# Graph network with five aggregation layers, layer norm and four dense phases

A Trainium2 kernel in raw Bass, and a series of changes to it. Each change is traced through the code, then its result is given.

The kernel builds a dense adjacency and per-node edge sums from an edge list, then runs five graph layers, a layer norm and four dense phases over it. sp issues most of the plain loads and stores, pool the indirect gathers, pe the matmuls and transposes into PSUM banks, act and dve most of the elementwise work between them. The build walks 7 chunks of 7 steps with 4 windows each: dve and act write one-hot rings, pe multiplies them into `bank(0)` to `bank(3)` and adds edge sums into `bank(4)`, and act, or dve in the slow pass, copies the sums to `es_out`. Later stages split each row group into a high and a low half-precision part in `parts` and take the node rows in 5 groups or 7 chunks. Every order between queues is an explicit semaphore count; thresholds with `START1`, `START16` or `GWIN` include counts given in advance, and `link` makes dve wait for its own last instruction.

## The inputs

The reference program's inputs, by name, type and shape:

~~~text
x: float32 [3125, 256]
src: int32 [53125]
dst: int32 [53125]
edge_attr_4: float32 [53125, 4]
L0_gnn_mlp_w: float32 [5, 512, 256]
L0_gnn_mlp_b: float32 [5, 256]
L0_gnn_ew1: float32 [5, 1, 128]
L0_gnn_ew2: float32 [5, 3, 128]
L0_gnn_bn_g: float32 [5, 256]
L0_gnn_bn_b: float32 [5, 256]
L1_gnn_W: float32 [256, 256]
L1_gnn_b: float32 [256]
L2_gnn_W1: float32 [256, 256]
L2_gnn_b1: float32 [256]
L2_gnn_W2: float32 [256, 256]
L2_gnn_b2: float32 [256]
L3_gnn_W: float32 [256, 256]
L3_gnn_b: float32 [256]
~~~

## The kernel

This version passes the check below. Parts that the changes do not touch are left out, as marked.

~~~python
import concourse.bass as bass
from concourse import mybir
from contextlib import ExitStack
P = 128
N = 3125
F = 256
E = 53125
LAYERS = 5
EPS = 1e-5
NB = -(-N // P)
NR = NB * P
TAIL = N - (NB - 1) * P
CH = 7
CW = 448
NPAD = CH * CW
LASTW = N - (CH - 1) * CW
SUBS = 4
SW = CW // SUBS
GB = 5
NG = NB // GB
GW = GB * P
GSLOT = [1, 1, 1, 0, 1]
CF = NB * CW
EC = -(-E // P)
ELAST = E - (P - 1) * EC
EB = 8
HB = 4
SB = 16
HALF1 = 7
EH = 2 * SB * HALF1
WD = 16
NW = NPAD // WD
NWH = [P, NW - P]
KW = 3
NK = KW * NW
COPIES = 8
FLD = 5
ROWE = P * FLD
CPR = 1 + EC + 4
GAP = CPR * P - EC * P - WD
ROUNDS = -(-E // (KW * P))
TURNS = NG + 1
GWIN = 4
CSTEP = CW // (WD * GWIN)
STEPS = CH * CSTEP
HC = NB * WD
START1, START2, START16 = 1, 2, 16
S_BN = 256.0
S_LN = 2048.0
S_TAB = 4096.0
INPUTS = ["x", "src", "dst", "edge_attr_4", "L0_gnn_mlp_w", "L0_gnn_mlp_b", "L0_gnn_ew1", "L0_gnn_ew2",
# ... lines 52 to 54 left out
    def __init__(self, eng, sem):
        self.eng, self.sem, self.n = eng, sem, 0
    def __call__(self, ins):
        ins.then_inc(self.sem, 1)
        self.n = self.n + 1
        self.eng.wait_ge(self.sem, self.n)
def build(nc, x, src, dst, attr, mlp_w, mlp_b, ew1, ew2, bn_g, bn_b, w_1, b_1, w_21, b_21, w_22, b_22,
          w_3, b_3, out):
    f32, f16, bf16, i32 = mybir.dt.float32, mybir.dt.float16, mybir.dt.bfloat16, mybir.dt.int32
    ALU = mybir.AluOpType
    ACT = mybir.ActivationFunctionType
    AX = mybir.AxisListType
    ds = bass.ds
    def flat(ap, offset, dims):
        return bass.AP(ap.tensor, offset, dims)
    ctx = ExitStack()
    with ctx:
        def sb(name, shape, dt):
            return ctx.enter_context(nc.sbuf_tensor(name, shape, dt))
        def sem(name):
            return ctx.enter_context(nc.semaphore(name))
        def dram(name, shape, dt):
            return nc.dram_tensor(name, shape, dt).ap()
# ... lines 78 to 91 left out
        def cut(base, at, n, dt=f32):
            v = base[:, at:at + n]
            return v if dt == f32 else v.bitcast(dt)
# ... lines 95 to 176 left out
        ps = ctx.enter_context(nc.psum_tensor("ps", [P, 8 * 512], f32))
        def bank(i, n=1):
            return ps[:, 512 * i:512 * (i + n)]
        acc = [[bank(2 * t + h)[:, 0:CW] for h in range(2)] for t in range(2)]
        lin = bank(4, 2)
        lin_h = [bank(4)[:, 0:CW], bank(5)[:, 0:CW]]
        lin_s = lin.rearrange("p (s f) -> p s f", f=F)
        turn_ps = [bank(6 + t)[0:SW, 0:GW // 2].bitcast(f16) for t in range(2)]
        ptr = [bank(2 + 3 * t, 3)[:, 0:GB * F] for t in range(2)]
        def adj_chunk(c):
            return adj[:, ds(c * CF, CF)].rearrange("p (b n) -> p b n", n=CW)
        (consts_i, consts, zeros_set, padded, attr_loaded, act_step, dist_ready, onehot_act, keys_ready, table_step, zero_stored, edges_loaded, fields_done, slo_stored, slo_loaded,
         hist_ready, hist_used, deg_done, root_in, root_out, onehot_t, tab_ready, sel_ready, sel_used,
         table_done, table_stored, part_ready, starts_ready, idx_ready, rows_stored,
         built, flag_ready, captured, cap_summed, adj_stored, adj_restored, dout_part, dout_ready, dout_stored,
         rows_loaded, dve_step, es_zeroed, vec_step, pad_step, settled, es_free, adj_turned, adj_turned_out, turn_even, turn_odd) = [sem(n) for n in (
             "consts_i consts zeros_set padded attr_loaded act_step dist_ready onehot_act keys_ready table_step zero_stored edges_loaded fields_done slo_stored slo_loaded "
             "hist_ready hist_used deg_done root_in root_out onehot_t tab_ready sel_ready sel_used "
             "table_done table_stored part_ready starts_ready idx_ready rows_stored "
             "built flag_ready captured cap_summed adj_stored adj_restored dout_part dout_ready dout_stored "
             "rows_loaded dve_step es_zeroed vec_step pad_step settled es_free adj_turned adj_turned_out turn_even turn_odd").split()]
        def settle(eng):
            eng.sem_inc(settled, 1)
        class Build:
            def __init__(self, way):
                self.gathered = sem(f"gathered_{way}")
                self.turned = sem(f"turned_{way}")
                self.turned_used = sem(f"turned_used_{way}")
                self.ring_ready = sem(f"ring_ready_{way}")
                self.ring_used = sem(f"ring_used_{way}")
                self.sums_done = sem(f"sums_done_{way}")
                self.win_kept = sem(f"win_kept_{way}")
                self.sums_kept = sem(f"sums_kept_{way}")
                self.es_stored = sem(f"es_stored_{way}")
# ... lines 211 to 223 left out
        def _(pool):
            nc.gpsimd.iota(iot_i, pattern=[[1, HC]], base=0, channel_multiplier=0).then_inc(consts_i, 1)
            nc.gpsimd.iota(pidx_i[:, :], pattern=[[0, 1]], base=0, channel_multiplier=1).then_inc(consts_i, 1)
            nc.gpsimd.memset(zeros, 0.0).then_inc(zeros_set, 1)
            def gather(b, base):
                for h in range(2):
                    for k in range(KW):
                        nc.gpsimd.indirect_dma_start(
                            win[h][0:NWH[h], k * ROWE:(k + 1) * ROWE], None, table,
                            bass.IndirectOffsetOnAxis(ap=idx[0:NWH[h], h * KW + k:h * KW + k + 1], axis=0),
                        ).then_inc(b.gathered, 16)
            pool.wait_ge(idx_ready, 1)
            pool.wait_ge(table_stored, 16 * (3 * COPIES + 1))
            gather(fast, 0)
            pool.wait_ge(flag_ready, 1)
            general = pool.value_load(flag[0:1, 0:1], min_val=0, max_val=1)
            with pool.If(general):
                pool.wait_ge(es_zeroed, 16 * CH)
                with pool.Fori(0, ROUNDS) as r:
                    pool.wait_ge(idx_ready, r + 2)
                    settle(pool)
                    gather(slow, r)
                    with pool.Fori(0, CH) as c:
                        pool.wait_ge(slow.sums_kept, START1 + (r * CH + c + 1))
                        pool.dma_start(edge_sum[:, ds(c * CW, CW)], es_out[0:12, :],
                                       accum_op=ALU.add).then_inc(slow.es_stored, 16)
                        pool.wait_ge(slow.es_stored, 16 * (r * CH + c + 1))
                        pool.sem_inc(es_free, 1)
            with pool.Else():
                pool.nop()
            def eye(c, b, at, p0, w):
                v = adj_chunk(c)[:, ds(b, 1), at:at + w].rearrange("p b n -> p (b n)")
                return nc.gpsimd.tensor_tensor(v, v, ident_h[:, p0:p0 + w], ALU.add)
            def eyes(c, j, t):
                if t == 0:
                    at = [(0, 0, P), (P, 0, P), (2 * P, 0, P), (3 * P, 0, CW - 3 * P)]
                    bs = [7 * j, 7 * j + 1, 7 * j + 2, 7 * j + 3]
                else:
                    at = [(0, 64, 64), (64, 0, P), (192, 0, P), (320, 0, P)]
                    bs = [7 * j + 3, 7 * j + 4, 7 * j + 5, 7 * j + 6]
                pool.wait_ge(op_loaded, 16 * (CH + c + 1))
                for b, (a, p0, w) in zip(bs, at):
                    last = eye(c, b, a, p0, w)
                last.then_inc(eye_added, 1)
# ... lines 268 to 272 left out
        def _(sp):
# ... lines 274 to 279 left out
            sp.wait_ge(padded, 2)
            sp.dma_start(att[0:P - 1, :, :], attr[0:full, :].rearrange("(p e) k -> p e k", e=EC)).then_inc(attr_loaded, 16)
            sp.dma_start(att[P - 1:P, 0:ELAST, :], attr[full:E, :].rearrange("(p e) k -> p e k", p=1)).then_inc(attr_loaded, 16)
            sp.wait_ge(zeros_set, 1)
            sp.wait_ge(fields_done, 1)
# ... lines 285 to 302 left out
            for t, row in enumerate((dinv_row, dinv2_row)):
                sp.dma_start(row.rearrange("(b p) -> p b", p=P), degs[:, 5, t, :], allow_slow_non_contiguous=True).then_inc(rows_stored, 16)
            sp.dma_start(table[0:1, :], sent[0:1, 0:P, :].rearrange("p e k -> p (e k)")).then_inc(table_stored, 16)
            for j in range(COPIES):
                at = (j * CPR * P + P - WD * j + P * EC) * FLD
                sp.dma_start(flat(table, at, [[GAP * FLD, 1], [1, GAP * FLD]]),
                             sent[0:1, :, :].rearrange("p e k -> p (e k)")).then_inc(table_stored, 16)
            for half, (lo, hi) in enumerate(((0, EH), (EH, EC))):
                sp.wait_ge(table_done, half + 1)
                for j in range(COPIES):
                    at = (j * CPR * P + P - WD * j + lo) * FLD
                    sp.dma_start(flat(table, at, [[EC * FLD, P], [1, (hi - lo) * FLD]]),
                                 tab[:, lo:hi, :].rearrange("p e k -> p (e k)")).then_inc(table_stored, 16)
            def store_adj(c, done):
                sp.dma_start(adj_dram[:, c * CW:(c + 1) * CW].rearrange("(b p) n -> p b n", p=P),
                             adj_chunk(c)).then_inc(done, 16)
            for c in range(CH):
                sp.wait_ge(fast.sums_kept, START1 + c + 1)
                sp.dma_start(edge_sum[:, c * CW:(c + 1) * CW], es_out[0:12, :]).then_inc(fast.es_stored, 16)
                sp.wait_ge(fast.win_kept, GWIN + (c + 1) * CSTEP * GWIN)
# ... lines 323 to 325 left out
            with sp.If(general):
                sp.wait_ge(fast.es_stored, START16 + 16 * CH)
                sp.wait_ge(zeros_set, 2)
                for c in range(CH):
                    sp.dma_start(edge_sum[:, c * CW:(c + 1) * CW], es_out[0:12, :]).then_inc(es_zeroed, 16)
                sp.wait_ge(built, 1)
                sp.wait_ge(adj_stored, 16 * CH)
# ... lines 333 to 360 left out
            def load_weights(l):
                sp.wait_ge(lin_done, START1 + CH * l + 1)
                sp.dma_start(wl, mlp_w[ds(l, 1), :, :].rearrange("l (k p) n -> p (l k) n", p=P)).then_inc(w_loaded, 16)
                for i in range(3):
                    sp.dma_start(ewt[4 * i:4 * i + 3, P:F], ew2[ds(l, 1), :, :].rearrange("l k n -> (l k) n")).then_inc(w_loaded, 16)
                    sp.dma_start(ewt[4 * i + 3:4 * i + 4, 0:P], ew1[ds(l, 1), :, :].rearrange("l k n -> (l k) n")).then_inc(w_loaded, 16)
            LAST = LAYERS - 1
            sp.wait_ge(adj_stored, 16 * CH)
            def store_raw(g, c):
                sp.wait_ge(lin_evac, START2 + 2 * g + 2)
                sp.dma_start(rawT[:, :, ds(c * CW, CW)].rearrange("h p n -> p h n"), nraw).then_inc(raw_stored, 16)
            def load_reverse(c):
                if c:
                    sp.wait_ge(op_loaded, 16 * c)
                sp.dma_start(adj_chunk(c), adjT_dram[:, ds(c * CW, CW)].rearrange("(b p) n -> p b n", p=P)).then_inc(op_loaded, 16)
# ... lines 376 to 407 left out
            def load_raw_group(l, g):
                if g >= 2:
                    sp.wait_ge(turned_grp, NG * (l + 1) + g - 1)
                    if l is not LAST:
                        settle(sp)
                        sp.wait_ge(hT_stored, 16 * (NG * (l + 1) + g - 1))
                sp.dma_start(rbuf[g % 2].rearrange("p (h n) -> p h n", h=2),
                             rawT[:, :, g * GW:(g + 1) * GW].rearrange("h p n -> p h n")).then_inc(grp_loaded[g % 2], 16)
# ... lines 416 to 428 left out
            sp.wait_ge(dout_stored, 16)
            sp.dma_start(nrow[:, 2, :], dout_row[0:NPAD].rearrange("(s p) -> p s", p=SW), allow_slow_non_contiguous=True).then_inc(rows_loaded, 16)
            sp.dma_start(nrow[:, 3, :], dinv2_row[0:NPAD].rearrange("(s p) -> p s", p=SW), allow_slow_non_contiguous=True).then_inc(rows_loaded, 16)
            products(LAST)
            sp.wait_ge(stats_done, START1 + CH * LAYERS)
            def load_x_group(g):
                v = xgrp[g % 2].rearrange("p (b f) -> p b f", f=F)
                if g < NG - 1:
                    sp.dma_start(v, x[g * GW:(g + 1) * GW, :].rearrange("(b p) f -> p b f", p=P)).then_inc(x_loaded[g % 2], 16)
                else:
                    sp.wait_ge(pad_set, 2)
                    sp.dma_start(v[:, 0:GB - 1, :], x[g * GW:(NB - 1) * P, :].rearrange("(b p) f -> p b f", p=P)).then_inc(x_loaded[g % 2], 16)
                    sp.dma_start(v[0:TAIL, GB - 1, :], x[(NB - 1) * P:N, :]).then_inc(x_loaded[g % 2], 16)
# ... lines 442 to 444 left out
            for g in range(NG):
                if g + 2 < NG:
                    load_raw_group(LAST, g + 2)
                sp.wait_ge(ln_rows, g + 1)
                sp.dma_start(xs[0][g * GW:(g + 1) * GW, :].rearrange("(b p) f -> p b f", p=P),
                             xgrp[g % 2].rearrange("p (b f) -> p b f", f=F)).then_inc(x_stored, 16)
                sp.wait_ge(x_stored, 16 * (g + 1))
                if g + 2 < NG:
                    sp.wait_ge(parts_hi, NG * LAYERS + g + 1)
                    sp.wait_ge(parts_lo, NG * LAYERS + g + 1)
                    load_x_group(g + 2)
            def load_rows(ph, g):
                sp.dma_start(rbuf[GSLOT[g]].rearrange("p (b f) -> p b f", f=F),
                             xs[ph][g * GW:(g + 1) * GW, :].rearrange("(b p) f -> p b f", p=P)).then_inc(grp_loaded[GSLOT[g]], 16)
            def rows_cut(ph, g):
                sp.wait_ge(parts_hi, NG * (LAYERS + ph) + g + 1)
                sp.wait_ge(parts_lo, NG * (LAYERS + ph) + g + 1)
            def load_operator(ph, c):
                sp.wait_ge(spmm_done, START2 + 2 * (CH * (LAYERS + ph) + c) + 2)
                op = adj_dram if ph == 0 else adjT_dram
                sp.dma_start(adj_chunk(c), op[:, ds(c * CW, CW)].rearrange("(b p) n -> p b n", p=P)).then_inc(op_loaded, 16)
                sp.wait_ge(op_loaded, 16 * (CH * (1 if ph == 0 else 2) + c + 1))
                settle(sp)
            for ph, (w, b) in enumerate(((w_1, b_1), (w_21, b_21), (w_22, b_22), (w_3, b_3))):
                base = CH * (LAYERS + ph)
                if ph:
                    sp.wait_ge(x_stored, 16 * (NG + CH * ph))
                    load_rows(ph, 3)
                    rows_cut(ph, 2)
                    load_rows(ph, 4)
                else:
                    rows_cut(ph, NG - 1)
                sp.wait_ge(lin_done, START1 + base + 1)
                if ph:
                    sp.wait_ge(y_ready, CH * ph)
                sp.dma_start(wt if ph == 3 else wd, w.rearrange("(h p) n -> p h n", p=P)).then_inc(bias_loaded, 16)
                sp.dma_start(bias[0:SW, :], flat(b, 0, [[0, SW], [1, F]])).then_inc(bias_loaded, 16)
                rows_cut(ph, NG - 1)
                def load_x(c, t, ph=ph):
                    sp.dma_start(rbuf[t][0:SW, 0:SUBS * F].rearrange("p (s f) -> p s f", f=F),
                                 xs[ph][ds(c * CW, CW), :].rearrange("(s p) f -> p s f", p=SW)).then_inc(xr_loaded[t], 16)
                def store_y(c, t, ph=ph, base=base):
                    sp.wait_ge(y_ready, CH * ph + c + 1)
                    v = rbuf[t][0:SW, 0:SUBS * F].rearrange("p (s f) -> p s f", f=F)
                    if ph < 3:
                        sp.dma_start(xs[ph + 1][ds(c * CW, CW), :].rearrange("(s p) f -> p s f", p=SW), v).then_inc(x_stored, 16)
                    elif isinstance(c, int) and c == CH - 1:
                        at = c * CW + (SUBS - 1) * SW
                        sp.dma_start(out[c * CW:at, :].rearrange("(s p) f -> p s f", p=SW), v[:, 0:SUBS - 1, :]).then_inc(x_stored, 16)
                        sp.dma_start(out[at:N, :], v[0:N - at, SUBS - 1, :]).then_inc(x_stored, 16)
                    else:
                        sp.dma_start(out[ds(c * CW, CW), :].rearrange("(s p) f -> p s f", p=SW), v).then_inc(x_stored, 16)
                def dense(c, t, first, ph=ph, base=base):
                    if ph == 2:
                        sp.wait_ge(y_ready, CH * ph + c)
                        sp.dma_start(xr2[0:SW, :, :], xs[1][ds(c * CW, CW), :].rearrange("(s p) f -> p s f", p=SW)).then_inc(xr2_loaded, 16)
                    if not first:
# ... lines 502 to 529 left out
        def _(act):
# ... lines 531 to 542 left out
            def last_block(w, u):
                nc.scalar.activation(dist[:, u, :], iot[:, 1:P + 1], ACT.Abs,
                                     bias=slom_neg[:, ds(w + (KW - 1) * NW, 1)]).then_inc(dist_ready, 1)
                act.wait_ge(dist_ready, w + 1)
                nc.scalar.activation(ring1[:, KW * u + KW - 1, :], dist[:, u, :], ACT.Relu,
                                     bias=ones_f[:, 0:1], scale=-1.0).then_inc(onehot_act, 1)
            act.wait_ge(keys_ready, 1)
            act.wait_ge(fast.turned, START1 + FLD)
            for u in range(GWIN):
                last_block(u, u)
            with act.Fori(0, CH) as c:
# ... lines 554 to 562 left out
                act.wait_ge(fast.es_stored, START16 + 16 * c)
                nc.scalar.activation(es_out[0:12, :], bank(4)[0:12, 0:CW], ACT.Copy).then_inc(fast.sums_kept, 1)
            def high(dst_part, src_rows, scale):
                return nc.scalar.activation(dst_part, src_rows, ACT.Identity, scale=scale)
# ... lines 567 to 575 left out
            def lin_out(l, c):
                g = CH * l + c
                act.wait_ge(lin_done, START1 + g + 2)
                act.wait_ge(raw_stored, START16 + 16 * g)
                act.wait_ge(stats_done, START1 + g)
                settle(act)
                for h in range(2):
                    nc.scalar.activation(nraw[:, h, :], lin_h[h], ACT.Relu,
                                         bias=fcol[:, 0, ds(l, 1), h]).then_inc(lin_evac, 1)
# ... lines 585 to 607 left out
            def normalize(l, g, func):
                k = g // 2 + 1
                act.wait_ge(grp_loaded[g % 2], 64 + 48 * l + 16 * k if g % 2 == 0 else 32 + 32 * l + 16 * k)
                v = rbuf[g % 2].rearrange("p (h n) -> p h n", h=2)
                for h in range(2):
                    last = nc.scalar.activation(v[:, h, :], v[:, h, :], func, bias=bnsc[:, 3, h:h + 1],
                                                scale=bnsc[:, 2, h:h + 1])
                last.then_inc(norm_done, 1)
            def turned_high(l, g):
                act.wait_ge(turned_grp, NG * (l + 1) + g + 1)
                for b in range(GB):
                    n = g * GB + b
                    last = high(parts[:, 0, n, :], ptr[g % 2][:, b * F:(b + 1) * F], scl[:, 0, n:n + 1])
                last.then_inc(parts_hi, 1)
# ... lines 622 to 639 left out
            def ln_root(n, rows, nb):
                act.wait_ge(ln_var, n)
                nc.scalar.activation(ln_r[0:rows, 1, 0:nb], ln_r[0:rows, 0, 0:nb], ACT.Sqrt).then_inc(ln_std, 1)
# ... lines 643 to 666 left out
                def agg_out(c, ph=ph, scale=scale):
                    g = CH * (LAYERS + ph) + c
                    act.wait_ge(lin_done, START1 + g + 1)
                    for h in range(2):
                        act.wait_ge(spmm_done, START2 + 2 * g + h + 1)
                        nc.scalar.activation(agg[:, h, :], acc_of(c)[h], ACT.Copy, scale=scale).then_inc(agg_evac, 1)
                def acc_of(c):
                    return acc[acc_t[0]]
# ... lines 675 to 690 left out
        def _(dve):
            V = nc.vector
# ... lines 693 to 713 left out
            V.memset(dst_i, 4095).then_inc(padded, 1)
            V.memset(att.rearrange("p e k -> p (e k)"), 0.0).then_inc(padded, 1)
            V.memset(ewt[:, :], 0.0)
            V.memset(sent.rearrange("p e k -> p (e k)"), 0.0)
# ... lines 718 to 735 left out
            link(V.tensor_copy(dhi_h, dhi_i))
            def hi_onehot(hi):
                return V.tensor_tensor(oh_hi, hi.unsqueeze(2).broadcast_to((P, EC, NB)),
                                       iot[:, 0:NB].unsqueeze(1).broadcast_to((P, EC, NB)), ALU.is_equal)
# ... lines 740 to 766 left out
            link(V.tensor_tensor(degs[:, 1, :, :], degs[:, 3, :, :], degs[:, 4, :, :], ALU.mult))
            V.tensor_scalar(degs[:, 5, :, :], degs[:, 1, :, :], 1.0 / S_BN, None, ALU.mult).then_inc(deg_done, 1)
            V.tensor_scalar(scl[:, :, :], degs[:, 1, :, :], S_BN, None, ALU.mult)
            link(V.tensor_scalar(degs[:, 2, 0, :], degs[:, 1, 0, :], S_TAB, None, ALU.mult))
            link(V.tensor_copy(dtab[:, 0, :], degs[:, 2, 0, :]))
            V.tensor_tensor(dtab[:, 1, :], degs[:, 2, 0, :], dtab[:, 0, :], ALU.subtract).then_inc(tab_ready, 1)
            link(hi_onehot(shi_h))
            n0 = link.n
            def lookup(i):
                link.n = n0 + 4 * i
                for t in range(2):
                    e0 = i * (2 * SB) + t * SB
                    v = sel[t].rearrange("p (e b) -> p e b", b=NB)
                    dve.wait_ge(sel_ready, 2 * i + t + 1)
                    link(V.tensor_tensor(v, bank(6 + t)[:, 0:SB * NB].rearrange("p (e b) -> p e b", b=NB),
                                         oh_hi[:, ds(e0, SB), :], ALU.mult))
                    dve.sem_inc(sel_used, 1)
                    link(V.tensor_reduce(dinvs[:, ds(e0, SB)], v, AX.X, ALU.add))
            def values(lo, hi):
                d = dinvs[:, lo:hi]
                steps(V.tensor_scalar(d, d, S_BN / S_TAB, None, ALU.mult))
                V.tensor_tensor(tab[:, lo:hi, 1:FLD], att[:, lo:hi, :], d.unsqueeze(2).broadcast_to((P, hi - lo, 4)),
                                ALU.mult).then_inc(table_done, 1)
            dve.wait_ge(attr_loaded, 32)
            steps = Steps(dve, table_step)
            with dve.Fori(0, HALF1) as i:
                lookup(i)
            link.n = n0 + 4 * HALF1
            values(0, EH)
            with dve.Fori(HALF1, EC // (2 * SB)) as i:
                lookup(i)
            link.n = n0 + 4 * (EC // (2 * SB))
            values(EH, EC)
            link(V.tensor_scalar(dwl_i, dst_i.rearrange("p (g x) -> p g x", x=WD)[:, :, WD - 1], 4, None,
                                 ALU.logical_shift_right))
            link(V.tensor_copy(dwl_h, dwl_i))
            link(V.tensor_tensor(cmp_h, iot[:, 0:NW].unsqueeze(2).broadcast_to((P, NW, 26)),
                                 dwl_h.unsqueeze(1).broadcast_to((P, NW, 26)), ALU.is_gt))
            V.tensor_reduce(part, cmp_h, AX.X, ALU.add).then_inc(part_ready, 1)
            link(V.memset(starts[:, :, :], 0))
            dve.wait_ge(starts_ready, 1)
            V.tensor_copy(starts[:, 0, 0:1], bank(5)[:, 32:33])
            link(V.tensor_copy(starts[0:NWH[1], 1, 0:1], bank(5)[0:NWH[1], 33:34]))
            V.tensor_scalar(starts[:, :, 1], starts[:, :, 0], COPIES - 1, None, ALU.bitwise_and)
            link(V.tensor_scalar(starts[:, :, 2], starts[:, :, 0], 3, None, ALU.logical_shift_right))
# ... lines 812 to 815 left out
            last.then_inc(idx_ready, 1)
            def split(b, r, f):
                val = bank(2 * (f % 2), 2).rearrange("p (k w) -> p k w", w=2 * P)[:, 0:KW, 0:NW]
                v = [v3[:, :, 4 * a + f - 1].rearrange("p (k w) -> p k w", w=NW) for a in range(3)]
                q1, q2 = (x.rearrange("p (k w) -> p k w", w=NW) for x in (rest1, rest2))
                dve.wait_ge(b.turned, START1 + FLD * r + f + 1)
                link(V.tensor_copy(v[0], val))
                link(V.tensor_tensor(q1, val, v[0], ALU.subtract))
                dve.sem_inc(b.turned_used, 1)
                link(V.tensor_copy(v[1], q1))
                link(V.tensor_tensor(q2, q1, v[1], ALU.subtract))
                link(V.tensor_copy(v[2], q2))
            def fields(b, r):
                dve.wait_ge(b.turned, START1 + FLD * r + 1)
                k3 = [x.rearrange("p (k w) -> p k w", w=NW) for x in (key_i, fa_i, mask)]
                link(V.tensor_copy(k3[0], bank(0, 2).rearrange("p (k w) -> p k w", w=2 * P)[:, 0:KW, 0:NW]))
                dve.sem_inc(b.turned_used, 1)
                link(V.tensor_scalar(fa_i, key_i, 4, 255, ALU.logical_shift_right, ALU.bitwise_and))
                V.tensor_tensor(k3[2], k3[1], iot_i[:, 0:NW].unsqueeze(1).broadcast_to((P, KW, NW)), ALU.is_equal)
                link(V.tensor_scalar(fb_i, key_i, 19, None, ALU.logical_shift_right))
                link(V.tensor_scalar(fa_i, key_i, WD - 1, None, ALU.bitwise_and))
                V.scalar_tensor_tensor(key2, fb_i, float(WD), fa_i, ALU.mult, ALU.add)
                link(V.scalar_tensor_tensor(dlom, fa_i, 1.0, mask, ALU.add, ALU.mult))
                link(V.tensor_scalar(fb_i, key_i, 12, P - 1, ALU.logical_shift_right, ALU.bitwise_and))
                link(V.scalar_tensor_tensor(slom, fb_i, 1.0, mask, ALU.add, ALU.mult))
            def one_hots(b, r, w0, step, s):
                dve.wait_ge(b.sums_done, r * STEPS + step + 1)
                d4 = dlom.rearrange("p (k w) -> p k w", w=NW)[:, :, ds(w0, GWIN)]
                V.tensor_tensor(ringd[:, ds(s, 1), :, :, :].rearrange("p s k w c -> p (s k) w c"), d4.unsqueeze(3).broadcast_to((P, KW, GWIN, WD)),
                                iot[:, 1:WD + 1].unsqueeze(1).unsqueeze(1).broadcast_to((P, KW, GWIN, WD)), ALU.is_equal)
                for u in range(GWIN):
                    dve.wait_ge(b.ring_used, r * NW + w0 + u + 1)
                    for k in range(KW):
                        at = ds(w0 + (k * NW + u), 1)
                        if b is slow or k < KW - 1:
                            V.tensor_scalar(ring1[:, KW * u + k, :], iot[:, 1:P + 1], slom[:, at], None, ALU.is_equal)
                        last = V.tensor_scalar(ring2[:, KW * u + k, :], iot[:, 0:HC], key2[:, at], None, ALU.is_equal)
                    last.then_inc(b.ring_ready, 1)
            dve.wait_ge(zero_stored, 16 * 6)
            dve.wait_ge(table_stored, 16 * (3 * COPIES + 1))
            n0 = link.n
            fields(fast, 0)
            V.tensor_reduce(flag_f[:, 0:1], mask, AX.X, ALU.add).then_inc(captured, 1)
            dve.wait_ge(captured, 1)
            V.memset(slom_neg[:, NK:NK + GWIN], 0.0)
            link(V.tensor_scalar(slom_neg[:, 0:NK], slom, -1.0, None, ALU.mult))
            dve.sem_inc(keys_ready, 1)
            for f in range(1, FLD):
                split(fast, 0, f)
            round_steps = link.n - n0 - 1
            with dve.Fori(0, CH) as c:
                with dve.Fori(0, CSTEP) as s:
# ... lines 868 to 875 left out
            with dve.If(general):
# ... lines 877 to 887 left out
                with dve.Fori(0, ROUNDS) as r:
                    link.n = n1 + r * (round_steps + 1)
                    dve.wait_ge(slow.turned, START1 + FLD * r)
                    link(V.tensor_scalar(idx[:, :], idx[:, :], float(KW), None, ALU.add))
                    dve.sem_inc(idx_ready, 1)
# ... lines 893 to 896 left out
                    with dve.Fori(0, CH) as c:
# ... lines 898 to 905 left out
                        dve.wait_ge(slow.sums_done, CSTEP + r * STEPS + (c + 1) * CSTEP)
                        dve.wait_ge(es_free, START1 + r * CH + c)
                        V.tensor_copy(es_out[0:12, :], bank(4)[0:12, 0:CW]).then_inc(slow.sums_kept, 1)
                dve.wait_ge(slow.es_stored, 16 * CH * ROUNDS)
                dve.wait_ge(slow.win_kept, GWIN + NW * ROUNDS)
# ... lines 911 to 913 left out
            pad_link = Steps(dve, pad_step)
            def low(part_lo, rows, scale, part_hi):
                return V.scalar_tensor_tensor(part_lo, rows, scale, part_hi, ALU.mult, ALU.subtract)
            for g in range(NG):
                if g == NG - 1:
                    dve.wait_ge(turned_grp, g - 1)
                    dve.wait_ge(parts_hi, g - 1)
                    dve.wait_ge(parts_lo, g - 1)
                    pad_link(V.memset(rbuf[0][:, (GB - 1) * F:GB * F], 0.0))
                    dve.sem_inc(pad_set, 1)
                dve.wait_ge(parts_hi, g + 1)
                for b in range(GB):
                    n = g * GB + b
                    last = low(parts[:, 1, n, :], rbuf[g % 2][:, b * F:(b + 1) * F], scl[:, 0, n:n + 1], parts[:, 0, n, :])
                last.then_inc(parts_lo, 1)
            def agg_out(l, c, t):
                g = CH * l + c
                dve.wait_ge(bc_loaded, 16 * (g + 1))
                dve.wait_ge(lin_done, START1 + g + 1)
                for h in range(2):
                    dve.wait_ge(spmm_done, START2 + 2 * g + h + 1)
                    V.tensor_tensor(agg[:, h, :], acc[t][h], bc, ALU.mult).then_inc(agg_evac, 1)
            def chunk_stats(l, c, width):
                dve.wait_ge(lin_evac, START2 + 2 * (CH * l + c) + 2)
                for h in range(2):
                    last = V.bn_stats(stats[:, h, ds(c, 1), :].rearrange("p c s -> p (c s)"), nraw[:, h, 0:width])
                last.then_inc(stats_done, 1)
            def norm_factors(l, steps):
                for h in range(2):
                    last = V.bn_aggr(mv[:, h, :], stats[:, h, :, :].rearrange("p c s -> p (c s)"))
# ... lines 944 to 953 left out
            def row_sums(c):
                V.tensor_reduce(dop[:, ds(c, 1), :].rearrange("p c b -> p (c b)"), adj_chunk(c), AX.X, ALU.add).then_inc(dout_part, 1)
            def layer(l, degrees=False):
# ... lines 957 to 965 left out
                chunk_stats(l, CH - 1, LASTW)
                dve.wait_ge(stats_done, START1 + CH * l + CH)
                settle(dve)
                norm_factors(l, link)
            dve.wait_ge(fcol_loaded, 48)
            link = Steps(dve, vec_step)
            def groups_low(l):
                for g in range(NG):
                    dve.wait_ge(parts_hi, NG * (l + 1) + g + 1)
                    for b in range(GB):
                        n = g * GB + b
                        last = low(parts[:, 1, n, :], ptr[g % 2][:, b * F:(b + 1) * F], scl[:, 0, n:n + 1], parts[:, 0, n, :])
                    last.then_inc(parts_lo, 1)
            layer(0, degrees=True)
            groups_low(0)
# ... lines 981 to 989 left out
            def layer_norm(v, rows, nb, n):
                for b in range(nb):
                    last = V.bn_stats(ln_st[0:rows, b, :], v[:, b, :])
                link(last)
                settle(dve)
                for b in range(nb):
                    last = V.bn_aggr(ln_mv[0:rows, b, :], ln_st[0:rows, b, :])
                link(last)
                link(V.tensor_scalar(ln_r[0:rows, 0, 0:nb], ln_mv[0:rows, 0:nb, 1], EPS, None, ALU.add))
                link(V.reciprocal(ln_r[0:rows, 0, 0:nb], ln_r[0:rows, 0, 0:nb]))
                dve.sem_inc(ln_var, 1)
                dve.wait_ge(ln_std, n)
                for b in range(nb):
                    last = V.tensor_scalar(v[:, b, :], v[:, b, :], ln_mv[0:rows, b, 0:1], ln_r[0:rows, 1, b:b + 1],
                                           ALU.subtract, ALU.mult)
                link(last)
            for g in range(NG):
                xg = xgrp[g % 2].rearrange("p (b f) -> p b f", f=F)
                if g == NG - 1:
                    dve.wait_ge(x_stored, 16 * (g - 1))
                    dve.wait_ge(parts_hi, NG * LAYERS + g - 1)
                    dve.wait_ge(parts_lo, NG * LAYERS + g - 1)
                    link(V.memset(xg[:, GB - 1, :], 0.0))
                    dve.sem_inc(pad_set, 1)
                dve.wait_ge(turned_grp, NG * LAYERS + g + 1)
                dve.wait_ge(x_loaded[g % 2], 16 * (g // 2 + 1) + 16 * (g == NG - 1))
                link(V.tensor_tensor(xgrp[g % 2], ptr[g % 2], xgrp[g % 2], ALU.add))
                layer_norm(xg, P, GB, g + 1)
                dve.sem_inc(ln_rows, 1)
                dve.wait_ge(parts_hi, NG * LAYERS + g + 1)
                for b in range(GB):
                    n = g * GB + b
                    last = low(parts[:, 1, n, :], xg[:, b, :], S_LN, parts[:, 0, n, :])
                last.then_inc(parts_lo, 1)
            dve.wait_ge(rows_loaded, 32)
            link(V.tensor_scalar(nrow[:, 1, :], nrow[:, 2, :], 1.0, None, ALU.min))
            link(V.tensor_scalar(nrow[:, 0, :], nrow[:, 2, :], 1.0, None, ALU.max))
            link(V.reciprocal(nrow[:, 0, :], nrow[:, 0, :]))
            link(V.tensor_tensor(nrow[:, 0, :], nrow[:, 0, :], nrow[:, 1, :], ALU.mult))
            def rows_low(ph, g):
                dve.wait_ge(parts_hi, NG * (LAYERS + ph) + g + 1)
                for b in range(GB):
                    n = g * GB + b
                    last = low(parts[:, 1, n, :], rbuf[GSLOT[g]][:, b * F:(b + 1) * F],
                               scl[:, 1, n:n + 1] if ph < 3 else S_LN, parts[:, 0, n, :])
                last.then_inc(parts_lo, 1)
            ln_n = NG
            for ph in range(4):
# ... lines 1038 to 1046 left out
                def rows_out(c, t, j, ph=ph):
# ... lines 1048 to 1052 left out
                    if ph in (0, 3):
                        for s in range(SUBS):
                            last = V.scalar_tensor_tensor(v[:, s, :], row_bias, col(1 if ph == 0 else 2, s), v[:, s, :], ALU.mult, ALU.add)
                        link(last)
                    dve.wait_ge(lin_done, START1 + g + 2)
                    for s in range(SUBS):
                        if ph == 0:
# ... lines 1060 to 1088 left out
        def _(pe):
            T = nc.tensor
# ... lines 1091 to 1117 left out
            def turn_fields(b, r):
                pe.wait_ge(b.gathered, 16 * 2 * KW * (r + 1))
                pe.wait_ge(b.win_kept, GWIN + NW * r)
                for f in range(FLD):
                    if f >= 2:
                        pe.wait_ge(b.turned_used, FLD * r + f - 1)
                    to = bank(2 * (f % 2), 2).rearrange("p (k w) -> p k w", w=2 * P)
                    for k in range(KW):
                        for h in range(2):
                            rows = win[h][0:NWH[h], k * ROWE:(k + 1) * ROWE].rearrange("w (e f) -> w e f", f=FLD)[:, :, f]
                            last = T.transpose(to[:, k, h * P:h * P + NWH[h]], rows, ident[0:NWH[h], 0:NWH[h]])
                    last.then_inc(b.turned, 1)
            def windows(b, r):
                with pe.Fori(0, CH) as c:
                    for s in range(CSTEP):
                        w0 = c * (CSTEP * GWIN) + s * GWIN
                        for u in range(GWIN):
                            pe.wait_ge(b.ring_ready, r * NW + w0 + u + 1)
                            if b is fast:
                                pe.wait_ge(onehot_act, w0 + u + 1)
                            pe.wait_ge(b.win_kept, r * NW + w0 + u + 1)
                            for k in range(KW):
                                last = T.matmul(bank(u)[:, 0:HC], ring1[:, KW * u + k, :], ring2[:, KW * u + k, :],
                                                start=(k == 0), stop=(k == KW - 1))
                            last.then_inc(b.ring_used, 1)
                        if s == 0:
                            pe.wait_ge(b.sums_kept, START1 + r * CH + c)
                        for u in range(GWIN):
                            for k in range(KW):
                                last = T.matmul(bank(4)[0:12, (s * GWIN + u) * WD:(s * GWIN + u + 1) * WD],
                                                v3[:, ds(w0 + (k * NW + u), 1), :].rearrange("p e c -> p (e c)"),
                                                ringd[:, s, k, u, :],
                                                start=(k == 0), stop=(k == KW - 1))
                        last.then_inc(b.sums_done, 1)
            turn_fields(fast, 0)
            pe.wait_ge(captured, 1)
            T.matmul(bank(7)[:, 0:1], ones_f, flag_f[:, 0:1], start=True, stop=True).then_inc(cap_summed, 1)
            windows(fast, 0)
            pe.wait_ge(flag_ready, 1)
# ... lines 1157 to 1172 left out
            def turn_output(l, g):
                pe.wait_ge(norm_done, NG * l + g + 1)
                v = rbuf[g % 2].rearrange("p (h n) -> p h n", h=2)
                for b in range(GB):
                    for h in range(2):
                        last = T.transpose(ptr[g % 2][:, b * F + h * P:b * F + (h + 1) * P],
                                           v[:, h, b * P:(b + 1) * P], ident[:, :])
                last.then_inc(turned_grp, 1)
            def turn_batch(l, k, m):
                pe.wait_ge(adj_turned_out, (l * (CH - 1) + k) * TURNS + m + 1)
                for i in range(GB):
                    if m < NG:
# ... lines 1185 to 1187 left out
                    last = T.transpose(turn_ps[m % 2][:, i * P:(i + 1) * P], rows, ident_h[:, :])
                last.then_inc(adj_turned, 1)
            def blocks(c, t, bs, edges):
                for b in bs:
                    for a in range(2):
# ... lines 1193 to 1198 left out
            def edge_term(g, t):
                pe.wait_ge(es_loaded, 16 * (g + 1))
                for h in range(2):
                    T.matmul(acc[t][h], ewt[:, h * P:(h + 1) * P], es[0:12, :], start=False,
                             stop=True).then_inc(spmm_done, 1)
# ... lines 1204 to 1241 left out
            def layer(l, turning, turn_group):
                turn_l = l if turning else None
                first_product(CH * l, NG * l, l, turn_group)
                with pe.Fori(0, CH // 2) as j:
                    for t in range(2):
                        product(CH * l + 2 * j + t + 1, 2 * j + t + 1, 1 - t, True, turn_l)
                        linear(l, 2 * j + t, t, j)
                linear(l, CH - 1, 0, CH // 2)
# ... lines 1250 to 1256 left out
                def operator_ready(c, ph=ph):
                    if ph == 0:
                        pe.wait_ge(op_loaded, 16 * (c + 1))
                    elif ph == 1:
                        pe.wait_ge(eye_added, c + 1)
                    elif ph == 3:
                        pe.wait_ge(op_loaded, 16 * (2 * CH + c + 1))
                def chunk_product(c, t, base=base):
                    operator_ready(c)
                    product(base + c, c, t, False)
# ... lines 1267 to 1293 left out
def kernel(**inputs):
# ... lines 1295 to 1299 left out
    for name in INPUTS:
        a = np.ascontiguousarray(inputs[name])
        arrays[f"in_{name}"] = a
        args.append(nc.dram_tensor(f"in_{name}", a.shape, mybir.dt.from_np(a.dtype), kind="ExternalInput").ap())
    args.append(nc.dram_tensor("out", (N, F), mybir.dt.float32, kind="ExternalOutput").ap())
# ... lines 1305 to 1308 left out
~~~

## The check

Each version is built for the chip and then run in the instruction-level simulator with its race detector on. The run must end, and the outputs must be finite and agree with the reference within bounds. A version can fail by a data race (a PSUM bank conflict among them), a semaphore race, a deadlock, NaN or inf, wrong values, a read of memory that it has not written, or a refusal by the build. The simulator fills memory that was never written with NaN and refuses most reads of bytes that still belong to an earlier tile.

## Change 1, to the kernel above

This one passes the check and is taken as given; a later change starts from it.

~~~diff
--- before.py
+++ after.py
@@ -189,12 +189,12 @@
          hist_ready, hist_used, deg_done, root_in, root_out, onehot_t, tab_ready, sel_ready, sel_used,
          table_done, table_stored, part_ready, starts_ready, idx_ready, rows_stored,
          built, flag_ready, captured, cap_summed, adj_stored, adj_restored, dout_part, dout_ready, dout_stored,
-         rows_loaded, dve_step, es_zeroed, vec_step, pad_step, settled, es_free, adj_turned, adj_turned_out, turn_even, turn_odd) = [sem(n) for n in (
+         rows_loaded, dve_step, pool_step, es_zeroed, vec_step, pad_step, settled, es_free, adj_turned, adj_turned_out, turn_even, turn_odd) = [sem(n) for n in (
              "consts_i consts zeros_set padded attr_loaded act_step dist_ready onehot_act keys_ready table_step zero_stored edges_loaded fields_done slo_stored slo_loaded "
              "hist_ready hist_used deg_done root_in root_out onehot_t tab_ready sel_ready sel_used "
              "table_done table_stored part_ready starts_ready idx_ready rows_stored "
              "built flag_ready captured cap_summed adj_stored adj_restored dout_part dout_ready dout_stored "
-             "rows_loaded dve_step es_zeroed vec_step pad_step settled es_free adj_turned adj_turned_out turn_even turn_odd").split()]
+             "rows_loaded dve_step pool_step es_zeroed vec_step pad_step settled es_free adj_turned adj_turned_out turn_even turn_odd").split()]
         def settle(eng):
             eng.sem_inc(settled, 1)
         class Build:
@@ -251,6 +251,24 @@
                         pool.sem_inc(es_free, 1)
             with pool.Else():
                 pool.nop()
+            pool_n = 0
+            scaled = [cut(work, at, F) for at in (10240, 10496, 12032, 12288)]
+            for g in range(NG):
+                pool.wait_ge(parts_hi, NG * LAYERS + g + 1)
+                pool.wait_ge(ln_rows, g + 1)
+                if g:
+                    pool.wait_ge(parts_lo, NG * LAYERS + g)
+                for bs in (range(GB - 1), range(GB - 1, GB)):
+                    for b in bs:
+                        nc.gpsimd.tensor_scalar(scaled[b % 4], xgrp[g % 2][:, b * F:(b + 1) * F], S_LN, None,
+                                                ALU.mult).then_inc(pool_step, 1)
+                    for b in bs:
+                        pool.wait_ge(pool_step, pool_n + bs[-1] + 1 + b)
+                        nc.gpsimd.tensor_tensor(parts[:, 1, g * GB + b, :], scaled[b % 4], parts[:, 0, g * GB + b, :],
+                                                ALU.subtract).then_inc(pool_step, 1)
+                    pool.wait_ge(pool_step, pool_n + 2 * (bs[-1] + 1))
+                pool_n += 2 * GB
+                pool.sem_inc(parts_lo, 1)
             def eye(c, b, at, p0, w):
                 v = adj_chunk(c)[:, ds(b, 1), at:at + w].rearrange("p b n -> p (b n)")
                 return nc.gpsimd.tensor_tensor(v, v, ident_h[:, p0:p0 + w], ALU.add)
@@ -1016,11 +1034,6 @@
                 link(V.tensor_tensor(xgrp[g % 2], ptr[g % 2], xgrp[g % 2], ALU.add))
                 layer_norm(xg, P, GB, g + 1)
                 dve.sem_inc(ln_rows, 1)
-                dve.wait_ge(parts_hi, NG * LAYERS + g + 1)
-                for b in range(GB):
-                    n = g * GB + b
-                    last = low(parts[:, 1, n, :], xg[:, b, :], S_LN, parts[:, 0, n, :])
-                last.then_inc(parts_lo, 1)
             dve.wait_ge(rows_loaded, 32)
             link(V.tensor_scalar(nrow[:, 1, :], nrow[:, 2, :], 1.0, None, ALU.min))
             link(V.tensor_scalar(nrow[:, 0, :], nrow[:, 2, :], 1.0, None, ALU.max))
@@ -1129,6 +1142,8 @@
                     last.then_inc(b.turned, 1)
             def windows(b, r):
                 with pe.Fori(0, CH) as c:
+                    pe.wait_ge(b.sums_kept, START1 + r * CH + c)
+                    settle(pe)
                     for s in range(CSTEP):
                         w0 = c * (CSTEP * GWIN) + s * GWIN
                         for u in range(GWIN):
@@ -1140,8 +1155,6 @@
                                 last = T.matmul(bank(u)[:, 0:HC], ring1[:, KW * u + k, :], ring2[:, KW * u + k, :],
                                                 start=(k == 0), stop=(k == KW - 1))
                             last.then_inc(b.ring_used, 1)
-                        if s == 0:
-                            pe.wait_ge(b.sums_kept, START1 + r * CH + c)
                         for u in range(GWIN):
                             for k in range(KW):
                                 last = T.matmul(bank(4)[0:12, (s * GWIN + u) * WD:(s * GWIN + u + 1) * WD],
~~~

## Change 2, on top of change 1

~~~diff
--- before.py
+++ after.py
@@ -1142,8 +1142,6 @@
                     last.then_inc(b.turned, 1)
             def windows(b, r):
                 with pe.Fori(0, CH) as c:
-                    pe.wait_ge(b.sums_kept, START1 + r * CH + c)
-                    settle(pe)
                     for s in range(CSTEP):
                         w0 = c * (CSTEP * GWIN) + s * GWIN
                         for u in range(GWIN):
@@ -1155,6 +1153,8 @@
                                 last = T.matmul(bank(u)[:, 0:HC], ring1[:, KW * u + k, :], ring2[:, KW * u + k, :],
                                                 start=(k == 0), stop=(k == KW - 1))
                             last.then_inc(b.ring_used, 1)
+                        if s == 0:
+                            pe.wait_ge(b.sums_kept, START1 + r * CH + c)
                         for u in range(GWIN):
                             for k in range(KW):
                                 last = T.matmul(bank(4)[0:12, (s * GWIN + u) * WD:(s * GWIN + u + 1) * WD],
~~~

The change moves pe's `sums_kept` wait in `windows` from the start of each chunk to just before the step-0 `bank(4)` matmuls, and drops `settle(pe)`. Two things are to be checked: whether each chunk's first `bank(4)` write still follows the copy of the previous sums to `es_out`, and whether `ring_ready`, `onehot_act` and `win_kept` alone order the `bank(u)` matmuls now ahead of the wait.

`if s == 0:` is a Python test in the unrolled loop over `s`, so pe still waits once per chunk for START1 + r * CH + c. The step-0 `bank(4)` matmuls stand directly behind that wait, and those of steps 1 to 6 later in the same queue. The copy to `es_out`, by act in the fast pass and by dve in the slow one, posts `sums_kept` on completion, once per chunk. One count is given in advance, so chunk c's first `bank(4)` write follows the copy of chunk c - 1.

The matmuls now ahead of the wait are the 4 * 3 of step 0, into `bank(0)` to `bank(3)`. For each window `ring_ready` covers dve's one-hots and `onehot_act` covers act's last block. `win_kept` starts at GWIN = 4, so w0 + u + 1 means that the previous window in `bank(u)` is out.

The copy reads `bank(4)`, and the PSUM page of the Trainium skill lets two engines work in different banks at once. `settle(pe)` only added to `settled`; a later wait closes no new circle.

Verdict: it passes the check.

Result: the version passed the check.

## Change 3, to the kernel above

~~~diff
--- before.py
+++ after.py
@@ -1007,8 +1007,6 @@
                 xg = xgrp[g % 2].rearrange("p (b f) -> p b f", f=F)
                 if g == NG - 1:
                     dve.wait_ge(x_stored, 16 * (g - 1))
-                    dve.wait_ge(parts_hi, NG * LAYERS + g - 1)
-                    dve.wait_ge(parts_lo, NG * LAYERS + g - 1)
                     link(V.memset(xg[:, GB - 1, :], 0.0))
                     dve.sem_inc(pad_set, 1)
                 dve.wait_ge(turned_grp, NG * LAYERS + g + 1)
@@ -1020,7 +1018,9 @@
                 for b in range(GB):
                     n = g * GB + b
                     last = low(parts[:, 1, n, :], xg[:, b, :], S_LN, parts[:, 0, n, :])
-                last.then_inc(parts_lo, 1)
+                link(last)
+                dve.sem_inc(parts_lo, 1)
+                dve.sem_inc(y_ready, 1)
             dve.wait_ge(rows_loaded, 32)
             link(V.tensor_scalar(nrow[:, 1, :], nrow[:, 2, :], 1.0, None, ALU.min))
             link(V.tensor_scalar(nrow[:, 0, :], nrow[:, 2, :], 1.0, None, ALU.max))
~~~

The change drops dve's `parts_hi` and `parts_lo` waits before the last group's `memset` of `xg`, and ends each layer-norm group with a `link` and increments of `parts_lo` and `y_ready`. Two things are to be checked: whether that `memset` still follows every read of the earlier group in the same `xgrp` buffer, and whether sp's `y_ready` thresholds still imply that the rows `store_y` stores are written.

The last group, g = 4, uses `xgrp[0]`, which group 2 used before it. `dve.wait_ge(x_stored, 16 * (g - 1))` asks for 48, the stores of groups 0 to 2. In group 3 dve already passed `dve.wait_ge(parts_hi, NG * LAYERS + g + 1)`, which is 29 and covers the removed 28. dve's own `low` reads of group 2 are finished, because `link(last)` waits for them. The `memset` stays behind all three readers.

In `store_y` sp waits `y_ready` at `CH * ph + c + 1`, which is one count per chunk and 7 per phase, with nothing in advance. The new `dve.sem_inc(y_ready, 1)` adds one count per layer-norm group, so `y_ready` stands at 5 before phase 0 has produced a row.

Phase 0's thresholds 1 to 5, for chunks 0 to 4, are then met at once. sp's store to `xs[ph + 1]` reads `rbuf[t]` while dve's `rows_out` has still to finish those rows: `V.scalar_tensor_tensor(v[:, s, :], row_bias` writes them, and a second loop over `s`, whose body is mostly left out, follows behind the wait on `lin_done`. Later chunks are released five counts early too. The read and the write are unordered.

Verdict: it fails with a data race.

Result: the version failed with a data race.

~~~text
RaceCondition: Single-core race (core 0)
READ(work) without proper synchronization with prior op WRITE(work) which is DVE instruction #2024, but this READ is only synchronized with DVE instructions through #2015. The current op is SDMA packets on HWDGE queue of SP (qSPDynamicHW) engines 0,1,2,3,4,5,6,7,8,9,10,11,12,13,14,15 (#318 on engine 0).
Prior Instruction I-4071 : DVE TensorScalarPtr out=[dt.float32@work_set+6400:[[12672, 112], [1, 256]]] in=[dt.float32@ps_set+2048:[[4096, 112], [1, 256]], dt.float32@nrow_set:R[DVE_tmp_4074][[112, 112], [1, 1]], dt.float32@work_set+6400:[[12672, 112], [1, 256]]] op0=AluOpType.mult reverse0=False op1=AluOpType.add reverse1=False apply_transpose=False is_tensor_scalar_addr=False is_scalar_tensor_tensor=True is_tensor_tensor_scan=False negate_second_output=False 
[cut]
~~~

## Change 4, to the kernel above

~~~diff
--- before.py
+++ after.py
@@ -1129,6 +1129,8 @@
                     last.then_inc(b.turned, 1)
             def windows(b, r):
                 with pe.Fori(0, CH) as c:
+                    pe.wait_ge(b.sums_kept, START1 + r * CH + c)
+                    settle(pe)
                     for s in range(CSTEP):
                         w0 = c * (CSTEP * GWIN) + s * GWIN
                         for u in range(GWIN):
@@ -1140,8 +1142,6 @@
                                 last = T.matmul(bank(u)[:, 0:HC], ring1[:, KW * u + k, :], ring2[:, KW * u + k, :],
                                                 start=(k == 0), stop=(k == KW - 1))
                             last.then_inc(b.ring_used, 1)
-                        if s == 0:
-                            pe.wait_ge(b.sums_kept, START1 + r * CH + c)
                         for u in range(GWIN):
                             for k in range(KW):
                                 last = T.matmul(bank(4)[0:12, (s * GWIN + u) * WD:(s * GWIN + u + 1) * WD],
~~~

The change moves pe's `sums_kept` wait in `windows` from just before the step-0 `bank(4)` matmuls to the start of each chunk, and follows it with `settle(pe)`. Two things are to be checked: whether act and dve can reach each awaited `sums_kept` count without matmuls that pe issues after the wait, and whether the `bank(4)` matmuls of a chunk follow the copy of the previous sums to `es_out`.

At the head of chunk c pe waits for START1 + r * CH + c: one count given in advance and r * CH + c copies. By then it has issued all 28 windows and 7 sum steps of chunk c - 1. act's copy of that chunk waits `fast.es_stored` for c - 1 stores, which follow earlier copies. act's one-hots run GWIN = 4 windows ahead: four precede the loop, and `slom_neg` has GWIN zeroed columns past `NK`. Its iteration c - 1 thus ends at window 28c + 3, whose ring slot window 28c - 1 frees.

In the slow pass dve's copy waits `slow.sums_done` through step 6, the last, of chunk c - 1 and `es_free`, posted after an earlier store. Step 0's 12 matmuls of chunk c feed none of these counts, and `settle(pe)` only increments `settled`.

The `bank(4)` matmuls stand later in pe's queue than the wait, in every step of the chunk. `sums_kept` is attached to the copy itself, and the PSUM page of the Trainium skill states that such updates fire on completion. The previous sums are therefore out before `bank(4)` is rewritten.

Verdict: it passes the check.

Result: the version passed the check.
